# Two cross-attention layers, an int8 feed-forward, then two banded attention layers

A Trainium2 kernel in raw Bass, and a series of changes to it. Each change is traced through the code, then its result is given.

TensorE, ScalarE, VectorE and GpSimd each run one unrolled instruction stream over 1024 tokens held as eight blocks of 128, and named semaphores carry the order between the streams and much of it within them. The first cross-attention runs as 32 query chunks whose maxima pass through the four-slot buffer `mneg`. An int8 feed-forward follows, with `xq` and `hq` as its quantised operands, and then a second cross-attention in 16 units. The two banded layers run as 16 tiles: query, key and value products use banks 0 to 2 of `ps`, scores use banks 3 and 4, transposes banks 5 and 6, and projections bank 7. Their gated feed-forward is cut into eight quarters of two blocks, interleaved with the tiles and sharing banks 0 to 2 except in the last quarter, with GpSimd adding the rotary pairs and the bias rows.

## The inputs

The reference program's inputs, by name, type and shape:

~~~text
x: float32 [8, 128, 128]
ctx_1024: float32 [8, 128, 128]
mask_Bx1xSxS2_if1: int32 [8, 1, 128, 128]
mask_BxSx1_ff1: float32 [8, 128, 1]
L0_xattn_Wv: float32 [128, 128]
L0_xattn_bv: float32 [128]
L0_xattn_Wk: float32 [128, 128]
L0_xattn_bk: float32 [128]
L0_xattn_Wq: float32 [128, 128]
L0_xattn_bq: float32 [128]
L0_xattn_Wo: float32 [128, 128]
L0_xattn_bo: float32 [128]
L0_xattn_rel_emb: float32 [128, 128]
L0_ffn_clip_x: float32 [1]
L0_ffn_clip_down: float32 [1]
L0_ffn_w_gate: float32 [352, 128]
L0_ffn_w_up: float32 [352, 128]
L0_ffn_w_down: float32 [128, 352]
L1_xattn_wq_w: float32 [128, 128]
L1_xattn_wq_b: float32 [128]
L1_xattn_wk_w: float32 [128, 128]
L1_xattn_wk_b: float32 [128]
L1_xattn_wv_w: float32 [128, 128]
L1_xattn_wv_b: float32 [128]
L1_xattn_wo_w: float32 [128, 128]
L1_xattn_wo_b: float32 [128]
L1_ffn_wqkv: float32 [2, 128, 1536]
L1_ffn_q_scale: float32 [2, 64]
L1_ffn_k_scale: float32 [2, 64]
L1_ffn_wo: float32 [2, 512, 128]
L1_ffn_ln_g: float32 [2, 128]
L1_ffn_ln_b: float32 [2, 128]
L1_ffn_w1: float32 [2, 128, 682]
L1_ffn_b1: float32 [2, 682]
L1_ffn_w2: float32 [2, 341, 128]
L1_ffn_b2: float32 [2, 128]
~~~

## The kernel

This version passes the check below. Parts that the changes do not touch are left out, as marked.

~~~python
from contextlib import ExitStack
import numpy as np
import concourse.bass as bass
from concourse import mybir
F32 = mybir.dt.float32
BF16 = mybir.dt.bfloat16
I32 = mybir.dt.int32
I8 = mybir.dt.int8
ALU = mybir.AluOpType
ACT = mybir.ActivationFunctionType
AX = mybir.AxisListType
P = 128
NB = 8
T = NB * P
H, D = 16, 8
G, HG = 2, 8
LH, LD = 8, 64
FT0 = (128, 128, 96)
I0 = sum(FT0)
FT1 = (128, 128, 85)
HID = sum(FT1)
QC = 8
NCH = P // QC
RING = 4
BANKS = 6
LAG = 4
EPS = 1e-5
MASKED = -float(2 ** 66)
BANDED = -float(2 ** 100)
QMAX = 127.0
SOFT = 1.0 / float(np.sqrt(np.float32(D)))
C_IDENT, C_SHIFT, C_BAND, C_ROWMASK, C_ROT, C_BANDX, C_END = 0, 128, 256, 384, 392, 648, 648 + 128
A_WQ, A_WK, A_WV, A_WO, A_BV, A_BO, A_BQK, A_REL, A_AM, A_END = 0, 256, 512, 640, 768, 896, 1024, 1028, 1028 + 512, 1548
B_WQ, B_WK, B_WV, B_WO, B_BV, B_BO, B_BQK, B_END = 0, 128, 256, 384, 512, 640, 768, 770
Q_WG, Q_WU, Q_WD, Q_CLIP, Q_END = 0, 384, 768, 1120, 1122
# ... lines 36 to 46 left out
def second_attention_pack(wq, wk, wv, wo, bq, bk, bv, bo):
    row = lambda b: np.broadcast_to(b, (P, P))
    return np.ascontiguousarray(np.concatenate([wq, wk, wv, wo, row(bv), row(bo), bq[:, None], bk[:, None]], 1))
# ... lines 50 to 69 left out
def build(nc, x_d, ctxT_d, maskT_d, const_d, l0_d, ffn0_d, l1_d, f_d, out_d):
    with ExitStack() as stack:
        def sb(name, shape, dt=F32):
            return stack.enter_context(nc.sbuf_tensor(name, [P, *shape], dt))
        sems = {}
        def sem(name):
            if name not in sems:
                sems[name] = stack.enter_context(nc.semaphore(name))
            return sems[name]
        X = sb("X", [NB, P])
        zv = sb("zv", [D + 1 + 2 * NB * H * (D + 1)])
        Y = sb("Y", [NB, P])
        ctxT = sb("ctxT", [T])
        YT = sb("YT", [T])
# ... lines 84 to 100 left out
        RSIZE = RING * 2 * NB * QC * HG
# ... lines 102 to 108 left out
        PT = sb("PT", [HG * NB * P])
        mneg = sb("mneg", [4, 4], BF16)
        O = sb("O", [NB, P])
        OT = sb("OT", [NB, P])
# ... lines 113 to 157 left out
        Z = view(zv[:, :], 0, NB, P)
        VP0 = zv[:, :]
        ps = stack.enter_context(nc.psum_tensor("ps", [P, 8, 512], F32))
# ... lines 161 to 170 left out
        HG_ = view(big, 4096, 3, T)
        gelu = view(big, 7168, 4, 256)
        blkf = blk[:, :, :, :, :].rearrange("p a b c d -> p (a b c d)").bitcast(F32)
        OA = full[:, 3, :].rearrange("p (j c) -> p j c", j=2)
        OU = full[:, 3, 0:512].rearrange("p (j c) -> p j c", j=2)
        PA = (view(blkf, 4096, HG, NB, P), view(big, 0, HG, NB, P))
        VPAD = view(blkf, 0, D + 1 + 2 * NB * H * (D + 1))
        kblk = view(blkf, 4096, HG, NB, P)
        R = view(blkf, 0, 2, T)
        SQ = view(blkf, 4096, T)
        T2 = view(blkf, 5120, T)
        QT = view(blkf, 6144, 2, 4, P)
        KT = view(blkf, 7168, 2, 4, P)
        VL = view(blkf, 9216, 3, LH, LD)
        LOT = full[:, 0, 0:512].rearrange("p (a b) -> p a b", a=4)
# ... lines 186 to 215 left out
        def _(pe):
            mm, tr = nc.tensor.matmul, nc.tensor.transpose
            def add(out, l, r, start=False):
                return mm(out, l, r, start=start, stop=False, skip_group_check=True)
# ... lines 220 to 490 left out
            def qkv(i, lo=0, hi=3):
                l, n = divmod(i, NB)
                pe.wait_ge(sem("zT"), n // 4 + 1 if l == 0 else 3 + n // 2)
                if i == 0:
                    pe.wait_ge(sem("less_max"), G * NB - 1 if hi == 2 else G * NB)
                else:
                    pe.wait_ge(sem("qkv_read"), i)
                    pe.wait_ge(sem("rotated"), i)
                if hidden_done[0]:
                    pe.wait_ge(sem("ghid"), 3 * hidden_done[0])
                for c in range(lo, hi):
                    m = mm(ps[:, c, :], hT[:, n, :], w_f[:, l, F_QKV + 512 * c:F_QKV + 512 * (c + 1)], start=True, stop=True)
                    if c >= 1:
                        m.then_inc(sem("qk_ps") if c == 1 else sem("v_tile_ps"), 1)
            def turn_qk(i):
                pe.wait_ge(sem("rope"), i + 1)
                if i == 0:
                    pe.wait_ge(sem("o_taken"), 8)
                elif i >= 2:
                    pe.wait_ge(sem("loT"), i - 1)
                else:
                    pe.wait_ge(sem("kT"), i)
                for c in range(2):
                    for j in range(4):
                        t = tr(ps[:, 5 + c, P * j:P * (j + 1)], R[:, i % 2, P * (4 * c + j):P * (4 * c + j + 1)], ident)
                t.then_inc(sem("qkT_ps"), 1)
            def score_band(i):
                if i >= 1:
                    pe.wait_ge(sem("lexp"), 2 * i)
                for c in range(2):
                    for s in range(2):
                        d, r = 64 * s, 64 * ((s + c) % 2)
                        add(ps[d:d + 64, 3 + c, :], ident_b[r:r + 64, r:r + 64],
                            band_b[r:r + 64, c, :].rearrange("p (o k) -> p o k", o=1).to_broadcast([64, 4, P]), start=True)
            def score(i):
                score_band(i)
                score_heads(i)
            def score_heads(i):
                pe.wait_ge(sem("kT"), i + 1)
                for h in range(LH):
                    d, j = 64 * (h % 2), h // 2
                    m = add(ps[:, 3 + h % 2, P * j:P * (j + 1)], QT[d:d + 64, i % 2, j, :], KT[d:d + 64, i % 2, j, :])
                m.then_inc(sem("lscores"), 1)
            def project_o(i):
                pe.wait_ge(sem("loT"), i + 1)
                if i >= 1:
                    pe.wait_ge(sem("z"), i)
                else:
                    pe.wait_ge(sem("res_added"), 6)
                for j in range(4):
                    m = mm(ps[:, 7, 0:P], LOT[:, j, :], w_f[:, i // NB, F_WO + P * j:F_WO + P * (j + 1)],
                           start=(j == 0), stop=(j == 3))
                m.then_inc(sem("lwo_ps"), 1)
            def turn_p(i):
                if i + 1 < 2 * NB:
                    pe.wait_ge(sem("kT"), i + 2)
                for c in range(2):
                    pe.wait_ge(sem("p_norm"), 2 * i + c + 1)
                    for j in range(4):
                        t = tr(ps[:, 5 + c, P * j:P * (j + 1)], S1[:, i % 2, P * (4 * c + j):P * (4 * c + j + 1)], ident)
                    t.then_inc(sem("pT_ps"), 1)
            def weigh(i):
                pe.wait_ge(sem("qkv_read"), i + 1)
                pe.wait_ge(sem("p_turned"), 2 * i + 2)
                for h in range(LH):
                    j, c = h // 2, h % 2
                    m = mm(ps[64 * c:64 * (c + 1), 5, P * j:P * (j + 1)], VL[:, i % 3, h, :],
                           P1[:, i % 2, P * (4 * c + j):P * (4 * c + j + 1)],
                           start=(j == 0), stop=True, skip_group_check=True)
                m.then_inc(sem("lo_ps"), 1)
            def shift_tokens(i, q):
                j = q % 4
                pe.wait_ge(sem("z"), 2 * q + 2)
                pe.wait_ge(sem("lexp"), 2 * i + 1 if i < 2 * NB else 4 * NB)
                if i >= 2 * NB:
                    pe.wait_ge(sem("yT"), 6 + q)
                mm(ps[:, 3, 0:P].rearrange("p (n e) -> p n e", n=2), const[:, C_SHIFT:C_SHIFT + P],
                   Z[:, 2 * j:2 * j + 2, 64:128], start=True, stop=True).then_inc(sem("shift_ps"), 1)
            def turn_norm(i, q):
                j = q % 4
                pe.wait_ge(sem("lexp"), 2 * i + 1 if i < 2 * NB else 4 * NB)
                for n in range(2):
                    pe.wait_ge(sem("y"), 3 * NB + 2 * q + n + 1)
                    t = tr(ps[:, 3, P * n:P * (n + 1)], Y[:, 2 * j + n, :], ident)
                t.then_inc(sem("yT_ps"), 1)
            def hidden_third(q, t, first):
                l, j = divmod(q, 4)
                r = FT1[t]
                for m in range(2):
                    x = mm(ps[0:r, first + t, 256 * m:256 * (m + 1)],
                           w_f[:, l, F_W1 + HID * m + P * t:F_W1 + HID * m + P * t + r],
                           YT[:, 256 * j:256 * (j + 1)], start=(m == 0), stop=True, skip_group_check=True)
                x.then_inc(sem("w1_ps"), 1)
            def hidden_wait(i, q):
                pe.wait_ge(sem("yT"), 7 + q)
                pe.wait_ge(sem("rotated"), min(i + 3, 2 * NB))
                pe.wait_ge(sem("qkv_read"), min(i + 3, 2 * NB))
                if hidden_done[0]:
                    pe.wait_ge(sem("ghid"), 3 * hidden_done[0])
                hidden_done[0] += 1
            def hidden(i, q):
                hidden_wait(i, q)
                for t in range(3):
                    hidden_third(q, t, 0)
            def last_hidden():
                pe.wait_ge(sem("yT"), 14)
                pe.wait_ge(sem("loT"), 2 * NB)
                for t in range(3):
                    hidden_third(7, t, 4)
            def last_down():
                pe.wait_ge(sem("result"), 3)
                for t, r in enumerate(FT1):
                    pe.wait_ge(sem("ghid"), 22 + t)
                    for n in range(2):
                        m = mm(ps[:, 7, P * n:P * (n + 1)], HG_[0:r, t, P * (6 + n):P * (7 + n)],
# ... lines 606 to 608 left out
            def down(i, q):
                l, j = divmod(q, 4)
                pe.wait_ge(sem("ghid"), 3 * q + 3)
                pe.wait_ge(sem("z"), min(i - 1, 2 * NB))
                if i > 2 * NB:
                    pe.wait_ge(sem("result"), q - 4)
# ... lines 615 to 688 left out
            def quarter_down_tile(i):
# ... lines 690 to 698 left out
                if i + 1 < 2 * NB:
# ... lines 700 to 703 left out
                    score_band(i + 1)
                pe.wait_ge(sem("z_down") if q < 4 else sem("result"), q + 1 if q < 4 else q - 3)
                project_o(i - 1)
                turn_p(i)
# ... lines 708 to 710 left out
            def quarter_hidden_tile(i):
                q = (i - 4) // 2
                if i + 2 < 2 * NB:
                    qkv(i + 2, 0, 2)
                project_o(i - 1)
                if i + 2 < 2 * NB:
                    qkv(i + 2, 2, 3)
                turn_norm(i, q)
                turn_qk(i + 1)
                pe.wait_ge(sem("yT"), 7 + q)
                score_band(i + 1)
                hidden_wait(i, q)
                for t in range(3):
                    hidden_third(q, t, 0)
                turn_p(i)
                score_heads(i + 1)
                weigh(i)
            for i in range(4, 2 * NB - 2, 2):
                quarter_hidden_tile(i)
                quarter_down_tile(i + 1)
            quarter_hidden_tile(2 * NB - 2)
            shift_tokens(2 * NB - 1, 6)
            pe.wait_ge(sem("loT"), 2 * NB - 1)
            turn_p(2 * NB - 1)
            project_o(2 * NB - 2)
# ... lines 736 to 740 left out
            down(17, 5)
            hidden_wait(16, 6)
            hidden_third(6, 0, 0)
            hidden_third(6, 1, 0)
# ... lines 745 to 751 left out
        def _(dve):
            v = nc.vector
            done = [0]
            def step(i):
                i.then_inc(sem("dve_steps"), 1)
                done[0] += 1
            def settle():
                dve.wait_ge(sem("dve_steps"), done[0])
# ... lines 760 to 764 left out
            def moments(k, src, lo, hi):
                for n in range(lo, hi):
                    step(v.bn_stats(stats[:, n, :], src[:, n, :]))
                settle()
                for n in range(lo, hi):
                    step(v.bn_aggr(mv[:, n, 0:2], stats[:, n, :]))
                settle()
                v.tensor_reduce(ve[:, lo:hi], mv[:, lo:hi, 1:3], AX.X, ALU.add).then_inc(sem("ln_var"), 1)
            def normalise(k, src, dst, name, lo, hi):
                dve.wait_ge(sem("ln_var"), k + 1)
                dve.wait_ge(sem("ln_root"), k + 1)
                newton(ve[:, lo:hi], r0[:, lo:hi], nt[:, :, lo:hi], rstd[:, lo:hi])
                for n in range(lo, hi):
                    v.tensor_scalar(dst[:, n, :], src[:, n, :], mv[:, n, 0:1], rstd[:, n:n + 1],
                                    ALU.subtract, ALU.mult).then_inc(sem(name), 1)
# ... lines 780 to 808 left out
            def set_ring(c):
                if c < RING - 1:
                    step(v.tensor_copy(pairs[:, c], one_query_twice(c)))
                    settle()
                else:
                    dve.wait_ge(sem("pairs"), c - RING + 2)
                src = pairs[:, c % RING].rearrange("p m q (x o) -> p (m q) x o", x=1)
                keep = keep_b[:, :].rearrange("p (m x o) -> p m x o", m=1, o=2)
                v.tensor_tensor(ring[:, c % RING].rearrange("p b n q (x o) -> p (b n q) x o", o=2),
                                src.to_broadcast([P, 2 * NB * QC, HG // 2, 2]),
                                keep.to_broadcast([P, 2 * NB * QC, HG // 2, 2]),
                                ALU.mult).then_inc(sem("ring"), 1)
# ... lines 821 to 833 left out
            def divide(g, c):
                dve.wait_ge(sem("oa_back"), 2 * g + c + 1)
                o = ps[:, 6 + c, :].rearrange("p (x r) -> p x r", r=32)[:, :, 0:2 * (D + 1)]\
                    .rearrange("p x (k d) -> p x k d", k=2)
                r = rec[:, 4 * c:4 * c + 4, :]
                halves = r.rearrange("p n (j k) -> p (n j) k", k=2)
                step(v.reciprocal(halves, o[:, :, :, D]))
                settle()
                step(v.tensor_tensor(r, r, w_x[:, A_AM + 4 * c:A_AM + 4 * c + 4].rearrange("p (n o) -> p n o", o=1)
                                     .to_broadcast([P, 4, HG]), ALU.mult))
                settle()
                for k in range(2):
                    out = O[:, 4 * c:4 * c + 4, 64 * g:64 * (g + 1)].rearrange("p n (j k d) -> p n j k d", k=2, d=D)
                    i = v.tensor_tensor(out[:, :, :, k, :], o[:, :, k, 0:D].rearrange("p (n j) d -> p n j d", n=4),
                                        halves[:, :, k:k + 1].rearrange("p (n j) o -> p n j o", n=4).to_broadcast([P, 4, 4, D]),
                                        ALU.mult)
                    if k == 0:
                        step(i)
                i.then_inc(sem("o_norm"), 1)
            def add_projection(a, c):
                dve.wait_ge(sem("bias_added"), a + 1)
                dve.wait_ge(sem("wo_ps"), 2 * a + c + 1)
                x = X[:, 4 * c:4 * c + 4, :]
                v.tensor_tensor(x, ps[:, (2 + c, 7)[a], :].rearrange("p (n e) -> p n e", n=4), x, ALU.add)\
                    .then_inc(sem("res_added"), 1)
                dve.wait_ge(sem("res_added"), 4 * a + c + 1)
# ... lines 860 to 927 left out
            for c in range(G * NCH + LAG - 1):
                if c + RING - 1 < G * NCH:
                    if c >= 1:
                        dve.wait_ge(sem("scores"), c)
                    set_ring(c + RING - 1)
                if c >= LAG - 1:
                    k = c - LAG + 1
                    if k < G * NCH - 1:
                        dve.wait_ge(sem(f"chunk_back{k % 4}"), 16 * (k // 4 + 1))
                        turned = turned_b[:, k % 4, :, :]
                    else:
                        dve.wait_ge(sem("last_turned"), 1)
                        turned = last_turned.rearrange("p (j k) -> p j k", j=4)
                    if k >= 4:
                        dve.wait_ge(sem("shifted"), k - 3)
                    v.tensor_reduce(mneg[:, k % 4, :], turned, AX.X, ALU.max).then_inc(sem("chunk_max"), 1)
                if c == 27:
                    divide(0, 0)
                if c in (2, 3, 4):
                    settle()
                    split_query_step(c - 2)
                if c in (6, 8, 10):
# ... lines 950 to 957 left out
                    quantise_weight((18, 19, 20, 21, 22, 24, 25).index(c))
            divide(0, 1)
            divide(1, 0)
            divide(1, 1)
            add_projection(0, 0)
            moments(1, X, 0, 4)
            add_projection(0, 1)
            normalise(1, X, Y, "y", 0, 4)
            def largest_row(c):
                dve.wait_ge(sem("y"), NB + 4 * c + 4)
                step(v.tensor_reduce(ymax[:, c:c + 1], Y[:, 4 * c:4 * c + 4, :], AX.XY, ALU.max, apply_absolute_value=True))
            moments(2, X, 4, NB)
            largest_row(0)
            normalise(2, X, Y, "y", 4, NB)
            largest_row(1)
            settle()
            v.tensor_tensor(pmax[:, 0:1], ymax[:, 0:1], ymax[:, 1:2], ALU.max).then_inc(sem("pmax"), 1)
            def activation_scale(k):
                dve.wait_ge(sem("spread"), k + 1)
                step(v.tensor_reduce(gmax[:, k:k + 1], ps[:, 5, 0:P], AX.X, ALU.max))
                settle()
                step(v.tensor_scalar(asc[:, k:k + 1], gmax[:, k:k + 1], sig[:, k:k + 1], 1.0 / QMAX, ALU.mult, ALU.mult))
                settle()
                step(v.reciprocal(ainv[:, k:k + 1], asc[:, k:k + 1]))
                settle()
            activation_scale(0)
            for c in range(2):
                dve.wait_ge(sem("yT"), 3 + c)
                v.tensor_scalar(int8[:, c, :], YT[:, 512 * c:512 * (c + 1)], ainv[:, 0:1], None, ALU.mult).then_inc(sem("x_int8"), 1)
            dve.wait_ge(sem("x_int8"), 2)
            v.tensor_copy(xq[:, 512:1024], int8[:, 1, :]).then_inc(sem("xq_last"), 1)
            v.tensor_scalar(gusc[:, :], wsc[:, 0:6], asc[:, 0:1], None, ALU.mult).then_inc(sem("gu_scale"), 1)
            dve.wait_ge(sem("gu_scale"), 1)
            for u in range(6):
# ... lines 992 to 994 left out
                v.scalar_tensor_tensor(h, ps[0:r, 2 * (u % 2) + 1, :], gusc[0:r, 3 + t:4 + t], silu[0:r, u % 2, :],
                                       ALU.mult, ALU.mult).then_inc(sem("hid"), 1)
                dve.wait_ge(sem("hid"), u + 1)
                step(v.tensor_reduce(hmax[0:r, u:u + 1], h, AX.X, ALU.max, apply_absolute_value=True))
            settle()
            v.tensor_reduce(pmax[:, 1:2], hmax[:, :], AX.X, ALU.max).then_inc(sem("pmax"), 1)
            activation_scale(1)
            for c in range(2):
                for t, r in enumerate(FT0):
                    v.tensor_scalar(int8[0:r, 3 * c + t, :], HID0[0:r, t, 512 * c:512 * (c + 1)], ainv[0:r, 1:2], None, ALU.mult)\
                        .then_inc(sem("h_int8"), 1)
                if c == 0:
                    dve.wait_ge(sem("h_int8"), 3)
                    v.tensor_copy(hq[0:r, 2, 0:512], int8[0:r, 2, :]).then_inc(sem("hq_last"), 1)
            def add_feed_forward(c):
                dve.wait_ge(sem("down_ps"), c + 1)
                t = St[:, c, :].rearrange("p (n e) -> p n e", n=4)
                x = X[:, 4 * c:4 * c + 4, :]
                step(v.scalar_tensor_tensor(t, ps[:, 6 + c, :].rearrange("p (n e) -> p n e", n=4), asc[:, 1:2],
                                            sdrow[:, :].rearrange("p (o e) -> p o e", o=1).to_broadcast([P, 4, P]),
                                            ALU.mult, ALU.mult))
                settle()
                v.tensor_tensor(x, t, x, ALU.add).then_inc(sem("res_added"), 1)
                dve.wait_ge(sem("res_added"), 3 + c)
# ... lines 1019 to 1058 left out
            def rotate(i):
                l = i // NB
                dve.wait_ge(sem("squared"), i + 1)
                u = ps[:, 0:2, :].rearrange("p s (h j) -> p s h j", h=LH)
                tab = tabs[:, l, :, :, :].rearrange("p c s (o j) -> p c s o j", o=1)
                if i == 0:
                    dve.wait_ge(sem("tables"), 1)
                if i >= 2:
                    dve.wait_ge(sem("qkT_ps"), i - 1)
                if i >= 1:
                    dve.wait_ge(sem("pair_sum"), i)
                step(v.tensor_tensor(heads(R[:, i % 2, :]), u, tab[:, 0].to_broadcast([P, 2, LH, LD]), ALU.mult))
                t2 = heads(T2)
                step(v.tensor_tensor(t2[:, :, :, 0:32], u[:, :, :, 32:64],
                                     tab[:, 1, :, :, 0:32].to_broadcast([P, 2, LH, 32]), ALU.mult))
                v.tensor_tensor(t2[:, :, :, 32:64], u[:, :, :, 0:32],
                                tab[:, 1, :, :, 32:64].to_broadcast([P, 2, LH, 32]), ALU.mult)\
                    .then_inc(sem("rotated"), 1)
            def sum_squares(i):
                dve.wait_ge(sem("squared"), i + 1)
                step(v.tensor_reduce(ss_floor[:, :, 0], SQ.rearrange("p (h j) -> p h j", j=LD), AX.X, ALU.add))
                settle()
                v.tensor_reduce(ss[:, :], ss_floor[:, :, :], AX.X, ALU.max).then_inc(sem("ss"), 1)
# ... lines 1082 to 1094 left out
            def add_output(i):
                n = i % NB
                dve.wait_ge(sem("lwo_ps"), i + 1)
                if i >= NB:
                    dve.wait_ge(sem("z_down"), n // 2 + 1)
                v.tensor_tensor(Z[:, n, :], ps[:, 7, 0:P], Z[:, n, :], ALU.add).then_inc(sem("z"), 1)
            def normalise_p(i, c):
                dve.wait_ge(sem("lexp"), 2 * i + c + 1)
                r = lrec[:, 4 * c:4 * c + 4]
                step(v.reciprocal(r, lsum[:, i % 2, 4 * c:4 * c + 4]))
                settle()
                p = S1[:, i % 2, 512 * c:512 * (c + 1)].rearrange("p (h k) -> p h k", h=4)
                v.tensor_tensor(p, p, r.rearrange("p (h o) -> p h o", o=1).to_broadcast([P, 4, P]), ALU.mult)\
                    .then_inc(sem("p_norm"), 1)
            def gate_third(q, t):
                l, j = divmod(q, 4)
                r = FT1[t]
                dve.wait_ge(sem("gelu"), 3 * q + t + 1)
                v.scalar_tensor_tensor(HG_[0:r, t, 256 * j:256 * (j + 1)], ps[0:r, t + 4 * (q == 7), 0:256],
                                       w_f[0:r, l, F_B1 + t:F_B1 + t + 1], gelu[0:r, (3 * q + t) % 4, :],
                                       ALU.add, ALU.mult).then_inc(sem("ghid"), 1)
            def gate(q):
                for t in range(3):
                    gate_third(q, t)
            def add_down(q):
                j = q % 4
                dve.wait_ge(sem("z_bias"), q + 1)
                dve.wait_ge(sem("w2_ps"), q + 1)
                z = Z[:, 2 * j:2 * j + 2, :]
                v.tensor_tensor(z, ps[:, 7, 0:256].rearrange("p (n e) -> p n e", n=2), z, ALU.add)\
                    .then_inc(sem("z_down") if q < 4 else sem("result"), 1)
            def quarter_moments(q):
                dve.wait_ge(sem("halves"), q + 1)
                moments(7 + q, O, 2 * (q % 4), 2 * (q % 4) + 2)
            def quarter_rows(q):
                normalise(7 + q, O, Y, "y", 2 * (q % 4), 2 * (q % 4) + 2)
            rotate(0)
            sum_squares(0)
            divide_batch(4)
            unit_norm(0)
# ... lines 1135 to 1160 left out
            for i in range(4, 2 * NB, 2):
                largest(i)
                unit_norm(i + 1)
                quarter_rows((i - 4) // 2)
                if i + 2 < 2 * NB:
                    rotate(i + 2)
                    sum_squares(i + 2)
                add_output(i - 1)
                normalise_p(i, 0)
                normalise_p(i, 1)
                if i + 2 == 2 * NB:
                    break
                i, q = i + 1, (i - 4) // 2
                for t in range(3):
                    gate_third(q, t)
                largest(i)
# ... lines 1177 to 1200 left out
        def _(act):
            a = nc.scalar.activation
            done = [0]
            def step(i):
                i.then_inc(sem("act_steps"), 1)
                done[0] += 1
            def settle():
                act.wait_ge(sem("act_steps"), done[0])
# ... lines 1209 to 1212 left out
            def norm_root(k):
                if k == 0:
                    lo, hi = 0, NB
                elif k < 7:
                    lo, hi = 4 - 4 * (k % 2), 8 - 4 * (k % 2)
                else:
                    lo, hi = 2 * ((k - 7) % 4), 2 * ((k - 7) % 4) + 2
                act.wait_ge(sem("ln_var"), k + 1)
                root(ve[:, lo:hi], lnv[:, lo:hi], r0[:, lo:hi], "ln_root")
# ... lines 1222 to 1231 left out
            def take_output(k, c):
                act.wait_ge(sem("oT_ps"), 2 * k + c + 1)
                a(OT[:, 4 * c:4 * c + 4, :], ps[:, (c, 7)[k], :].rearrange("p (n e) -> p n e", n=4), ACT.Copy)\
                    .then_inc(sem("oT"), 1)
# ... lines 1236 to 1266 left out
            for i in range(G * NCH + LAG):
# ... lines 1268 to 1280 left out
                if i == 6:
                    act.wait_ge(sem("query_low"), 1)
                    a(part1[0:64, 0, :], high_b[0:64, :], ACT.Copy).then_inc(sem("query_split"), 1)
                if i == 7:
                    a(part1[64:128, 1, :], high_b[64:128, :], ACT.Copy).then_inc(sem("query_split"), 1)
                if i + RING < G * NCH:
                    set_pairs(i + RING)
                if i >= LAG:
                    c, q = i - LAG, (i - LAG) % NCH * QC
                    act.wait_ge(sem("shifted"), c + 1)
                    a(PA[c // NCH][:, :, :, q:q + QC], ps[:, c % BANKS, :].rearrange("p (n q h) -> p h n q", q=QC, n=NB),
                      ACT.Exp, scale=SOFT).then_inc(sem("expd"), 1)
# ... lines 1293 to 1296 left out
            take_outputs(1, 1)
            take_output(0, 0)
            take_output(0, 1)
            act.wait_ge(sem("wqT_ps"), 1)
            for m in range(2):
                a(wqT[:, m, :], ps[:, 4, 192 * m:192 * m + I0 // 2].bitcast(BF16), ACT.Copy).then_inc(sem("wqT"), 1)
            norm_root(1)
            act.wait_ge(sem("wqT_ps"), 2)
            for t, r in enumerate(FT0):
                a(wdT[0:r, t, :], ps[0:r, 5, 64 * t:64 * (t + 1)].bitcast(BF16), ACT.Copy).then_inc(sem("wqT"), 1)
            a(sdrow[:, :], ps[:, 5, 192:192 + P], ACT.Copy).then_inc(sem("wqT"), 1)
            norm_root(2)
            take_projection(4, w_x1, 0, 0, B_BQK + 1)
# ... lines 1310 to 1312 left out
            act.wait_ge(sem("x_int8"), 1)
            a(xq[:, 0:512], int8[:, 0, :], ACT.Copy).then_inc(sem("xq"), 1)
            act.wait_ge(sem("gu_scale"), 1)
            for u in range(6):
                t, r = u % 3, FT0[u % 3]
                act.wait_ge(sem("gateup"), u + 1)
                if u >= 2:
                    act.wait_ge(sem("hid"), u - 1)
                a(silu[0:r, u % 2, :], ps[0:r, 2 * (u % 2), :], ACT.Silu, scale=gusc[0:r, t:t + 1]).then_inc(sem("silu"), 1)
            nc.scalar.preload_act_table_set(roots)
            for c in range(2):
                for t, r in enumerate(FT0[0:2 + c]):
                    act.wait_ge(sem("h_int8"), 3 * c + t + 1)
                    a(hq[0:r, t, 512 * c:512 * (c + 1)], int8[0:r, 3 * c + t, :], ACT.Copy).then_inc(sem("hq"), 1)
            def take_rows1(c):
                act.wait_ge(sem("yT_ps"), 5 + c)
                a(YT[:, 512 * c:512 * (c + 1)], ps[:, 6 + c, :], ACT.Identity, bias=0.0, scale=1.0).then_inc(sem("yT"), 1)
            def take_queries1(c):
                act.wait_ge(sem("proj_ps"), 6 + c)
                a(full[:, 2, 512 * c:512 * (c + 1)], ps[:, (4, 7)[c], :], ACT.Identity, bias=w_x1[:, B_BQK:B_BQK + 1])\
                    .then_inc(sem("proj"), 1)
            norm_root(3)
            take_rows1(0)
            take_queries1(0)
            norm_root(4)
            def take_turned_z(h):
                act.wait_ge(sem("zT_ps"), h + 1)
                z = ps[:, (7, 4)[h], :].rearrange("p (n t) -> p n t", n=4)
                step(a(hT[0:64, 4 * h:4 * h + 4, :], z[0:64], ACT.Copy))
                a(hT[64:128, 4 * h:4 * h + 4, 1:P], z[64:128, :, 0:P - 1], ACT.Copy).then_inc(sem("zT"), 1)
            def take_next_z(q):
                j = q % 4
                act.wait_ge(sem("zT_ps"), 3 + q)
                z = ps[:, 4, 0:256].rearrange("p (n t) -> p n t", n=2)
                step(a(hT[0:64, 2 * j:2 * j + 2, :], z[0:64], ACT.Copy))
                a(hT[64:128, 2 * j:2 * j + 2, 1:P], z[64:128, :, 0:P - 1], ACT.Copy).then_inc(sem("zT"), 1)
            def square(i):
                act.wait_ge(sem("qk_ps"), i + 1)
                if i >= 1:
                    act.wait_ge(sem("ss"), i)
                a(SQ, ps[:, 0:2, :].rearrange("p b c -> p (b c)"), ACT.Square).then_inc(sem("squared"), 1)
            def take_v(i):
                act.wait_ge(sem("v_tile_ps"), i + 1)
                if i >= 3:
                    act.wait_ge(sem("lo_ps"), i - 2)
                a(VL[:, i % 3, :, 0:LD], ps[:, 2, :].rearrange("p (h d) -> p h d", h=LH), ACT.Copy)\
                    .then_inc(sem("qkv_read"), 1)
            def head_root(i):
                act.wait_ge(sem("ss"), i + 1)
                root(ss[:, :], lss[:, :], lr0[:, :], "root")
            def take_turned_o(i):
                act.wait_ge(sem("lo_ps"), i + 1)
                if i >= 1:
                    act.wait_ge(sem("lwo_ps"), i)
                a(LOT, ps[:, 5, :].rearrange("p (j t) -> p j t", j=4), ACT.Copy).then_inc(sem("loT"), 1)
            def take_turned_qk(i):
                act.wait_ge(sem("qkT_ps"), i + 1)
                if i >= 2:
                    act.wait_ge(sem("lscores"), i - 1)
                step(a(QT[:, i % 2, :, :], ps[:, 5, :].rearrange("p (j t) -> p j t", j=4), ACT.Copy))
                a(KT[:, i % 2, :, :], ps[:, 6, :].rearrange("p (j k) -> p j k", j=4), ACT.Copy).then_inc(sem("kT"), 1)
            def exponential_half(i, c):
                act.wait_ge(sem("lmax"), i + 1)
                if i >= 2:
                    act.wait_ge(sem("pT_ps"), 2 * (i - 1))
                for j in range(4):
                    k = 4 * c + j
                    e = a(S1[:, i % 2, P * k:P * (k + 1)], ps[:, 3 + c, P * j:P * (j + 1)], ACT.Exp,
                          bias=lneg[:, i % 2, k:k + 1], accum_out=lsum[:, i % 2, k:k + 1])
                e.then_inc(sem("lexp"), 1)
            def exponential(i):
                exponential_half(i, 0)
                exponential_half(i, 1)
            def take_turned_p(i):
                for c in range(2):
                    act.wait_ge(sem("pT_ps"), 2 * i + c + 1)
                    if i >= 2:
                        act.wait_ge(sem("lo_ps"), i - 1)
                    a(P1[:, i % 2, 512 * c:512 * (c + 1)], ps[:, 5 + c, :], ACT.Copy).then_inc(sem("p_turned"), 1)
            def take_lower_half(q):
                j = q % 4
                act.wait_ge(sem("z"), 2 * q + 2)
                step(a(O[:, 2 * j:2 * j + 2, 0:64], Z[:, 2 * j:2 * j + 2, 0:64], ACT.Copy))
            def take_shifted_half(q):
                j = q % 4
                settle()
                act.wait_ge(sem("shift_ps"), q + 1)
                a(O[:, 2 * j:2 * j + 2, 64:128], ps[:, 3, 0:P].rearrange("p (n e) -> p n e", n=2), ACT.Copy)\
                    .then_inc(sem("halves"), 1)
            def take_quarter_norm(q):
                l, j = divmod(q, 4)
                act.wait_ge(sem("yT_ps"), 7 + q)
                a(YT[:, 256 * j:256 * (j + 1)], ps[:, 3, 0:256], ACT.Identity, bias=w_f[:, l, F_LN + 1:F_LN + 2],
                  scale=w_f[:, l, F_LN:F_LN + 1]).then_inc(sem("yT"), 1)
            def take_gelu(q):
                l = q // 4
                for t, r in enumerate(FT1):
                    u = 3 * q + t
                    act.wait_ge(sem("w1_ps"), u + 1)
                    if u >= 4:
                        act.wait_ge(sem("ghid"), u - 3)
                    a(gelu[0:r, u % 4, :], ps[0:r, t + 4 * (q == 7), 256:512], ACT.Gelu,
                      bias=w_f[0:r, l, F_B1 + 3 + t:F_B1 + 4 + t]).then_inc(sem("gelu"), 1)
            def take_batch(n):
                act.wait_ge(sem("weighed1"), 2 * n + 2)
                if n >= 2:
                    act.wait_ge(sem("o_back"), n - 1)
                a(OU[:, n % 2, :], ps[:, 6, 0:2 * P], ACT.Copy).then_inc(sem("o_taken"), 1)
            U = G * NB
            for u in range(U + 1):
                if u >= 1:
                    w = u - 1
                    for c in range(2):
                        act.wait_ge(sem("turned1"), 2 * w + c + 1)
                        if w >= 2:
                            act.wait_ge(sem("weighed1"), w - 1)
                        a(P1[:, w % 2, 512 * c:512 * (c + 1)], ps[:, 4 + c, :], ACT.Copy).then_inc(sem("pt1"), 1)
                if u == 11:
                    take_output(1, 0)
# ... lines 1432 to 1436 left out
                if u == 15:
                    act.wait_ge(sem("scores1"), G * NB)
                    square(0)
                if u < U:
                    act.wait_ge(sem("less_max"), u + 1)
                    a(S1[:, u % 2, :], S1[:, u % 2, :], ACT.Exp, scale=SOFT).then_inc(sem("exp1"), 1)
                if u == 1:
                    take_rows1(1)
                if u == 3:
                    take_queries1(1)
                if u >= 3 and u % 2 == 1:
                    take_batch((u - 3) // 2)
                if u == 16:
                    take_v(0)
            head_root(0)
            square(1)
# ... lines 1453 to 1472 left out
                take_turned_p(i)
                head_root(i + 2)
                if i == 3:
                    norm_root(7)
            for i in range(4, 2 * NB, 2):
                q, more = (i - 4) // 2, i + 2 < 2 * NB
                take_turned_o(i - 1)
                exponential_half(i, 0)
                if more:
                    square(i + 2)
                exponential_half(i, 1)
                take_quarter_norm(q)
                if more:
                    take_v(i + 2)
                take_turned_qk(i + 1)
                if not more:
                    break
                head_root(i + 2)
                nc.scalar.preload_act_table(ACT.Gelu)
                take_gelu(q)
                take_turned_p(i)
                nc.scalar.preload_act_table_set(roots)
                i = i + 1
                exponential(i)
                square(i + 2)
                take_turned_o(i - 1)
                take_lower_half(q + 1)
                take_shifted_half(q + 1)
                if q < 4:
                    take_next_z(q)
                take_turned_qk(i + 1)
                take_v(i + 2)
                take_turned_p(i)
# ... lines 1506 to 1528 left out
        def _(pool):
            g_ = nc.gpsimd
            row = lambda t: t.rearrange("p (o e) -> p o e", o=1).to_broadcast([P, NB, P])
            g_.memset(VP0, 0.0).then_inc(sem("values_zeroed"), 1)
            pool.wait_ge(sem("values_zeroed"), 1)
            g_.memset(VP0[:, D + 1:].rearrange("p (r c) -> p r c", c=2 * (D + 1))[:, :, D:D + 1], 1.0)\
                .then_inc(sem("value_ones"), 1)
            def add_bias(k, bo, y):
                pool.wait_ge(sem("y"), y)
                g_.tensor_tensor(X[:, :, :], X[:, :, :], row(bo), ALU.add).then_inc(sem("bias_added"), 1)
            pool.wait_ge(sem("l0_in"), 16)
            pool.wait_ge(sem("scores"), NCH + 2)
            add_bias(0, w_x[:, A_BO:A_BO + P], NB)
            pool.wait_ge(sem("expd"), G * NCH)
            g_.memset(VPAD, 0.0).then_inc(sem("rows_zeroed"), 1)
            pool.wait_ge(sem("rows_zeroed"), 1)
            g_.memset(VPAD[:, D + 1:].rearrange("p (r c) -> p r c", c=2 * (D + 1))[:, :, D:D + 1], 1.0)\
                .then_inc(sem("rows_ones"), 1)
            pool.wait_ge(sem("proj"), 5)
            pool.wait_ge(sem("gu_scale"), 1)
            for h in range(HG):
                g_.tensor_scalar(kblk[:, h, :, :], full[:, 0, :].rearrange("p (n t) -> p n t", n=NB),
                                 const[:, C_ROWMASK + h:C_ROWMASK + h + 1], 1.0, ALU.mult, ALU.mult)\
                    .then_inc(sem("key_blocks"), 1)
            pool.wait_ge(sem("rows_scaled"), 1)
            for n in range(4, NB):
                g_.tensor_scalar(Y[:, n, :], X[:, n, :], mv[:, n, 0:1], rstd[:, n:n + 1], ALU.subtract, ALU.mult)\
                    .then_inc(sem("y"), 1)
            pool.wait_ge(sem("l1_in"), 16)
            add_bias(1, w_x1[:, B_BO:B_BO + P], 3 * NB)
            pool.wait_ge(sem("bias_added"), 2)
            g_.memset(hT[64:128, :, 0:1], 0.0).then_inc(sem("h_zeroed"), 1)
            pool.wait_ge(sem("h_zeroed"), 1)
            pool.wait_ge(sem("f_in"), 32)
            pool.wait_ge(sem("const_in"), 16)
            rot = const[:, C_ROT:C_ROT + 256].rearrange("p (s c j) -> p c s j", s=2, c=2)
            for l in range(2):
                sc = w_f[:, l, F_SC:F_SC + P].rearrange("p (s j) -> p s j", s=2)
                g_.tensor_tensor(tabs[:, l, 0, :, :], rot[:, 0], sc, ALU.mult).then_inc(sem("pool_steps"), 1)
                for k in (0, 32):
                    i = g_.tensor_tensor(tabs[:, l, 1, :, k:k + 32], rot[:, 1, :, k:k + 32], sc[:, :, 32 - k:64 - k], ALU.mult)
                    i.then_inc(sem("tables") if l == 1 and k == 32 else sem("pool_steps"), 1)
            bias_row = lambda t: t.rearrange("p (o e) -> p o e", o=1).to_broadcast([P, 2, P])
            def sum_pairs(i):
                pool.wait_ge(sem("rotated"), i + 1)
                if i >= 6 and i % 2 == 0:
                    pool.wait_ge(sem("p_norm"), 2 * (i - 2) + 2)
                g_.tensor_tensor(R[:, i % 2, :], R[:, i % 2, :], T2, ALU.add).then_inc(sem("pair_sum"), 1)
            for i in range(4):
                sum_pairs(i)
            for q in range(8):
                for i in range(4 + 2 * q, min(6 + 2 * q, 2 * NB)):
                    sum_pairs(i)
                l, j = divmod(q, 4)
                z, x = Z[:, 2 * j:2 * j + 2, :], X[:, 2 * j:2 * j + 2, :]
                pool.wait_ge(sem("halves"), q + 1)
                i = g_.tensor_tensor(z, z, bias_row(w_f[:, l, F_B2:F_B2 + P]), ALU.add)
                if l == 1:
                    i.then_inc(sem("z_bias1"), 1)
                    pool.wait_ge(sem("z_bias1"), j + 1)
                    i = g_.tensor_tensor(z, z, x, ALU.add)
                i.then_inc(sem("z_bias"), 1)
def kernel(**inputs):
# ... lines 1592 to 1617 left out
    args = [nc.dram_tensor(f"{k}_dram", a.shape, mybir.dt.from_np(a.dtype), kind="ExternalInput").ap()
            for k, a in arrays.items()]
    out = nc.dram_tensor("out_dram", (P, NB, P), F32, kind="ExternalOutput").ap()
# ... lines 1621 to 1624 left out
~~~

## The check

Each version is built for the chip and then run in the instruction-level simulator with its race detector on. The run must end, and the outputs must be finite and agree with the reference within bounds. A version can fail by a data race (a PSUM bank conflict among them), a semaphore race, a deadlock, NaN or inf, wrong values, a read of memory that it has not written, or a refusal by the build. The simulator fills memory that was never written with NaN and refuses most reads of bytes that still belong to an earlier tile.

## Change 1, to the kernel above

~~~diff
--- before.py
+++ after.py
@@ -1300,6 +1300,7 @@
             act.wait_ge(sem("wqT_ps"), 1)
             for m in range(2):
                 a(wqT[:, m, :], ps[:, 4, 192 * m:192 * m + I0 // 2].bitcast(BF16), ACT.Copy).then_inc(sem("wqT"), 1)
+            take_output(0, 1)
             norm_root(1)
             act.wait_ge(sem("wqT_ps"), 2)
             for t, r in enumerate(FT0):
@@ -1321,20 +1322,16 @@
                 a(silu[0:r, u % 2, :], ps[0:r, 2 * (u % 2), :], ACT.Silu, scale=gusc[0:r, t:t + 1]).then_inc(sem("silu"), 1)
             nc.scalar.preload_act_table_set(roots)
             for c in range(2):
-                for t, r in enumerate(FT0[0:2 + c]):
+                for t in range(2):
                     act.wait_ge(sem("h_int8"), 3 * c + t + 1)
-                    a(hq[0:r, t, 512 * c:512 * (c + 1)], int8[0:r, 3 * c + t, :], ACT.Copy).then_inc(sem("hq"), 1)
-            def take_rows1(c):
+                    a(hq[:, t, 512 * c:512 * (c + 1)], int8[:, 3 * c + t, :], ACT.Copy).then_inc(sem("hq"), 1)
+            for c in range(2):
+                norm_root(3 + c)
                 act.wait_ge(sem("yT_ps"), 5 + c)
                 a(YT[:, 512 * c:512 * (c + 1)], ps[:, 6 + c, :], ACT.Identity, bias=0.0, scale=1.0).then_inc(sem("yT"), 1)
-            def take_queries1(c):
                 act.wait_ge(sem("proj_ps"), 6 + c)
-                a(full[:, 2, 512 * c:512 * (c + 1)], ps[:, (4, 7)[c], :], ACT.Identity, bias=w_x1[:, B_BQK:B_BQK + 1])\
+                a(full[:, 2, 512 * c:512 * (c + 1)], ps[:, 4 + c, :], ACT.Identity, bias=w_x1[:, B_BQK:B_BQK + 1])\
                     .then_inc(sem("proj"), 1)
-            norm_root(3)
-            take_rows1(0)
-            take_queries1(0)
-            norm_root(4)
             def take_turned_z(h):
                 act.wait_ge(sem("zT_ps"), h + 1)
                 z = ps[:, (7, 4)[h], :].rearrange("p (n t) -> p n t", n=4)
@@ -1440,10 +1437,6 @@
                 if u < U:
                     act.wait_ge(sem("less_max"), u + 1)
                     a(S1[:, u % 2, :], S1[:, u % 2, :], ACT.Exp, scale=SOFT).then_inc(sem("exp1"), 1)
-                if u == 1:
-                    take_rows1(1)
-                if u == 3:
-                    take_queries1(1)
                 if u >= 3 and u % 2 == 1:
                     take_batch((u - 3) // 2)
                 if u == 16:
@@ -1550,10 +1543,6 @@
                 g_.tensor_scalar(kblk[:, h, :, :], full[:, 0, :].rearrange("p (n t) -> p n t", n=NB),
                                  const[:, C_ROWMASK + h:C_ROWMASK + h + 1], 1.0, ALU.mult, ALU.mult)\
                     .then_inc(sem("key_blocks"), 1)
-            pool.wait_ge(sem("rows_scaled"), 1)
-            for n in range(4, NB):
-                g_.tensor_scalar(Y[:, n, :], X[:, n, :], mv[:, n, 0:1], rstd[:, n:n + 1], ALU.subtract, ALU.mult)\
-                    .then_inc(sem("y"), 1)
             pool.wait_ge(sem("l1_in"), 16)
             add_bias(1, w_x1[:, B_BO:B_BO + P], 3 * NB)
             pool.wait_ge(sem("bias_added"), 2)
~~~

The change adds a `take_output(0, 1)` call, shortens the ScalarE `hq` copies to two per half, performs the second `YT` and query copies before the unit loop with queries read from bank `4 + c`, and drops four GpSimd normalisations of `Y`. Two things are to be checked: whether every slice of `hq` that is read has been written, and whether `y` reaches the `3 * NB` that `add_bias` awaits.

After the diff ScalarE copies `hq` blocks 0 and 1 in both halves, and VectorE still copies `hq[0:r, 2, 0:512]`. The write of `hq[0:96, 2, 512:1024]`, made before at c = 1, t = 2, is taken away and the diff puts none in its place. `turn_norm` counts `y` from `3 * NB`, so 24 increments come first; four were the dropped GpSimd ones, and `add_bias` still waits for 24. Both places are faults, but both lie in or behind the int8 feed-forward.

Earlier, ScalarE meets `take_output(0, 1)` twice, before and after the `wqT` copies. Both calls write `OT[:, 4:8, :]` from bank 1 and wait for `oT_ps` >= 2, which the first call has already seen. The other wait between them, `wqT_ps` >= 1, announces transposed weights in bank 4. Neither counts the end of the first copy; `oT` does, and ScalarE does not await it.

The second write of `OT` is unordered against the first, a data race met before either other fault. The repeat also raises `oT` a third time ahead of `take_output(1, 0)`.

Verdict: it fails with a data race.

Result: the version failed with a data race.

~~~text
RaceCondition: Single-core race (core 0)
WRITE(OT) without proper synchronization with prior op WRITE(OT) which is Activation instruction #116, but this WRITE is only synchronized with Activation instructions through #115.
Prior Instruction I-5739 : ACT Activation wait:S[oT_ps]>=2 out=[dt.float32@OT_set+512:[[1024, 128], [1, 512]]] in=[dt.float32@ps_set+512:[[4096, 128], [1, 512]], 0, 1, 0] func=ActivationFunctionType.Copy  update:S[oT]++1
Current Instruction I-5744 : ACT Activation wait:S[oT_ps]>=2 out=[dt.float32@OT_set+512:[[1024, 128], [1, 512]]] in=[dt.float32@ps_set+512:[[4096, 128], [1, 512]], 0, 1, 0] func=ActivationFunctionType.Copy  update:S[oT]++1
~~~

## Change 2, to the kernel above

~~~diff
--- before.py
+++ after.py
@@ -497,7 +497,7 @@
                     pe.wait_ge(sem("qkv_read"), i)
                     pe.wait_ge(sem("rotated"), i)
                 if hidden_done[0]:
-                    pe.wait_ge(sem("ghid"), 3 * hidden_done[0])
+                    pe.wait_ge(sem("ghid"), 3 * hidden_done[0] - (hi == 2))
                 for c in range(lo, hi):
                     m = mm(ps[:, c, :], hT[:, n, :], w_f[:, l, F_QKV + 512 * c:F_QKV + 512 * (c + 1)], start=True, stop=True)
                     if c >= 1:
@@ -541,14 +541,16 @@
                     m = mm(ps[:, 7, 0:P], LOT[:, j, :], w_f[:, i // NB, F_WO + P * j:F_WO + P * (j + 1)],
                            start=(j == 0), stop=(j == 3))
                 m.then_inc(sem("lwo_ps"), 1)
-            def turn_p(i):
+            def turn_p_half(i, c):
                 if i + 1 < 2 * NB:
                     pe.wait_ge(sem("kT"), i + 2)
-                for c in range(2):
-                    pe.wait_ge(sem("p_norm"), 2 * i + c + 1)
-                    for j in range(4):
-                        t = tr(ps[:, 5 + c, P * j:P * (j + 1)], S1[:, i % 2, P * (4 * c + j):P * (4 * c + j + 1)], ident)
-                    t.then_inc(sem("pT_ps"), 1)
+                pe.wait_ge(sem("p_norm"), 2 * i + c + 1)
+                for j in range(4):
+                    t = tr(ps[:, 5 + c, P * j:P * (j + 1)], S1[:, i % 2, P * (4 * c + j):P * (4 * c + j + 1)], ident)
+                t.then_inc(sem("pT_ps"), 1)
+            def turn_p(i):
+                turn_p_half(i, 0)
+                turn_p_half(i, 1)
             def weigh(i):
                 pe.wait_ge(sem("qkv_read"), i + 1)
                 pe.wait_ge(sem("p_turned"), 2 * i + 2)
@@ -588,10 +590,6 @@
                 if hidden_done[0]:
                     pe.wait_ge(sem("ghid"), 3 * hidden_done[0])
                 hidden_done[0] += 1
-            def hidden(i, q):
-                hidden_wait(i, q)
-                for t in range(3):
-                    hidden_third(q, t, 0)
             def last_hidden():
                 pe.wait_ge(sem("yT"), 14)
                 pe.wait_ge(sem("loT"), 2 * NB)
@@ -715,14 +713,19 @@
                 project_o(i - 1)
                 if i + 2 < 2 * NB:
                     qkv(i + 2, 2, 3)
+                turn_qk(i + 1)
                 turn_norm(i, q)
-                turn_qk(i + 1)
                 pe.wait_ge(sem("yT"), 7 + q)
+                pe.wait_ge(sem("qkv_read"), min(i + 3, 2 * NB))
+                if hidden_done[0]:
+                    pe.wait_ge(sem("ghid"), 3 * hidden_done[0])
+                hidden_third(q, 2, 0)
                 score_band(i + 1)
                 hidden_wait(i, q)
-                for t in range(3):
-                    hidden_third(q, t, 0)
-                turn_p(i)
+                hidden_third(q, 0, 0)
+                turn_p_half(i, 0)
+                hidden_third(q, 1, 0)
+                turn_p_half(i, 1)
                 score_heads(i + 1)
                 weigh(i)
             for i in range(4, 2 * NB - 2, 2):
@@ -1164,10 +1167,11 @@
                 quarter_rows((i - 4) // 2)
                 if i + 2 < 2 * NB:
                     rotate(i + 2)
+                normalise_p(i, 0)
+                normalise_p(i, 1)
+                if i + 2 < 2 * NB:
                     sum_squares(i + 2)
                 add_output(i - 1)
-                normalise_p(i, 0)
-                normalise_p(i, 1)
                 if i + 2 == 2 * NB:
                     break
                 i, q = i + 1, (i - 4) // 2
@@ -1383,12 +1387,14 @@
             def exponential(i):
                 exponential_half(i, 0)
                 exponential_half(i, 1)
+            def take_turned_half(i, c):
+                act.wait_ge(sem("pT_ps"), 2 * i + c + 1)
+                if i >= 2:
+                    act.wait_ge(sem("lo_ps"), i - 1)
+                a(P1[:, i % 2, 512 * c:512 * (c + 1)], ps[:, 5 + c, :], ACT.Copy).then_inc(sem("p_turned"), 1)
             def take_turned_p(i):
-                for c in range(2):
-                    act.wait_ge(sem("pT_ps"), 2 * i + c + 1)
-                    if i >= 2:
-                        act.wait_ge(sem("lo_ps"), i - 1)
-                    a(P1[:, i % 2, 512 * c:512 * (c + 1)], ps[:, 5 + c, :], ACT.Copy).then_inc(sem("p_turned"), 1)
+                take_turned_half(i, 0)
+                take_turned_half(i, 1)
             def take_lower_half(q):
                 j = q % 4
                 act.wait_ge(sem("z"), 2 * q + 2)
@@ -1404,15 +1410,16 @@
                 act.wait_ge(sem("yT_ps"), 7 + q)
                 a(YT[:, 256 * j:256 * (j + 1)], ps[:, 3, 0:256], ACT.Identity, bias=w_f[:, l, F_LN + 1:F_LN + 2],
                   scale=w_f[:, l, F_LN:F_LN + 1]).then_inc(sem("yT"), 1)
+            def take_gelu_third(q, t):
+                l, r, u = q // 4, FT1[t], 3 * q + t
+                act.wait_ge(sem("w1_ps"), 3 * q + ((2, 3, 1)[t] if q < 6 else t + 1))
+                if u >= 4:
+                    act.wait_ge(sem("ghid"), u - 3)
+                a(gelu[0:r, u % 4, :], ps[0:r, t + 4 * (q == 7), 256:512], ACT.Gelu,
+                  bias=w_f[0:r, l, F_B1 + 3 + t:F_B1 + 4 + t]).then_inc(sem("gelu"), 1)
             def take_gelu(q):
-                l = q // 4
-                for t, r in enumerate(FT1):
-                    u = 3 * q + t
-                    act.wait_ge(sem("w1_ps"), u + 1)
-                    if u >= 4:
-                        act.wait_ge(sem("ghid"), u - 3)
-                    a(gelu[0:r, u % 4, :], ps[0:r, t + 4 * (q == 7), 256:512], ACT.Gelu,
-                      bias=w_f[0:r, l, F_B1 + 3 + t:F_B1 + 4 + t]).then_inc(sem("gelu"), 1)
+                for t in range(3):
+                    take_gelu_third(q, t)
             def take_batch(n):
                 act.wait_ge(sem("weighed1"), 2 * n + 2)
                 if n >= 2:
@@ -1480,18 +1487,20 @@
                 exponential_half(i, 0)
                 if more:
                     square(i + 2)
+                    take_v(i + 2)
+                take_quarter_norm(q)
                 exponential_half(i, 1)
-                take_quarter_norm(q)
-                if more:
-                    take_v(i + 2)
                 take_turned_qk(i + 1)
                 if not more:
                     break
+                nc.scalar.preload_act_table(ACT.Gelu)
+                take_turned_half(i, 0)
+                take_gelu_third(q, 0)
+                take_turned_half(i, 1)
+                take_gelu_third(q, 1)
+                take_gelu_third(q, 2)
+                nc.scalar.preload_act_table_set(roots)
                 head_root(i + 2)
-                nc.scalar.preload_act_table(ACT.Gelu)
-                take_gelu(q)
-                take_turned_p(i)
-                nc.scalar.preload_act_table_set(roots)
                 i = i + 1
                 exponential(i)
                 square(i + 2)
~~~

The change issues the hidden thirds in the order 2, 0, 1, interleaves them with halves of `turn_p`, reorders the matching VectorE and ScalarE work, and lowers one `ghid` wait in `qkv`. Two things are to be checked: whether each `take_gelu_third` waits for the `w1_ps` count of its own third, and whether the `ghid` count in `qkv` covers every bank that call overwrites.

In `quarter_hidden_tile`, with q from 0 to 5, TensorE issues thirds 2, 0 and 1, raising `w1_ps` to 3q+1, 3q+2 and 3q+3. `take_gelu_third` adds `(2, 3, 1)[t]` to 3q, so t = 0 awaits 3q+2, t = 1 awaits 3q+3 and t = 2 awaits 3q+1. Quarter 6 starts with thirds 0 and 1 and `last_hidden` loops upward, matching `t + 1`. Each GELU waits for its own third.

`qkv(i + 2, 0, 2)` overwrites banks 0 and 1, which held thirds 0 and 1 of the previous quarter. VectorE gates thirds 0, 1, 2 in that order, one `ghid` each, after that third's `gelu`. With `hidden_done[0]` at 3 the wait is 8: thirds 0 and 1 of quarter 2. Bank 2 is written by `qkv(i + 2, 2, 3)`, which awaits 9. Both calls are covered.

The early `hidden_third(q, 2, 0)` reuses bank 2 after `qkv_read` reaches i+3. `take_v(i + 2)` raises it, now ahead of `take_quarter_norm(q)` on ScalarE, so nothing behind that wait is needed.

Verdict: it passes the check.

Result: the version passed the check.

## Change 3, to the kernel above

~~~diff
--- before.py
+++ after.py
@@ -932,15 +932,10 @@
                     set_ring(c + RING - 1)
                 if c >= LAG - 1:
                     k = c - LAG + 1
-                    if k < G * NCH - 1:
-                        dve.wait_ge(sem(f"chunk_back{k % 4}"), 16 * (k // 4 + 1))
-                        turned = turned_b[:, k % 4, :, :]
-                    else:
-                        dve.wait_ge(sem("last_turned"), 1)
-                        turned = last_turned.rearrange("p (j k) -> p j k", j=4)
-                    if k >= 4:
-                        dve.wait_ge(sem("shifted"), k - 3)
-                    v.tensor_reduce(mneg[:, k % 4, :], turned, AX.X, ALU.max).then_inc(sem("chunk_max"), 1)
+                    dve.wait_ge(sem(f"chunk_back{k % 4}"), 16 * (k // 4 + 1))
+                    if k >= 2:
+                        dve.wait_ge(sem("shifted"), k - 1)
+                    v.tensor_reduce(mneg[:, k % 2, :], turned_b[:, k % 4, :, :], AX.X, ALU.max).then_inc(sem("chunk_max"), 1)
                 if c == 27:
                     divide(0, 0)
                 if c in (2, 3, 4):
@@ -961,15 +956,13 @@
             divide(1, 1)
             add_projection(0, 0)
             moments(1, X, 0, 4)
+            normalise(1, X, Y, "y", 0, 4)
             add_projection(0, 1)
-            normalise(1, X, Y, "y", 0, 4)
-            def largest_row(c):
+            moments(2, X, 4, NB)
+            normalise(2, X, Y, "y", 4, NB)
+            for c in range(2):
                 dve.wait_ge(sem("y"), NB + 4 * c + 4)
                 step(v.tensor_reduce(ymax[:, c:c + 1], Y[:, 4 * c:4 * c + 4, :], AX.XY, ALU.max, apply_absolute_value=True))
-            moments(2, X, 4, NB)
-            largest_row(0)
-            normalise(2, X, Y, "y", 4, NB)
-            largest_row(1)
             settle()
             v.tensor_tensor(pmax[:, 0:1], ymax[:, 0:1], ymax[:, 1:2], ALU.max).then_inc(sem("pmax"), 1)
             def activation_scale(k):
@@ -1003,9 +996,8 @@
                 for t, r in enumerate(FT0):
                     v.tensor_scalar(int8[0:r, 3 * c + t, :], HID0[0:r, t, 512 * c:512 * (c + 1)], ainv[0:r, 1:2], None, ALU.mult)\
                         .then_inc(sem("h_int8"), 1)
-                if c == 0:
-                    dve.wait_ge(sem("h_int8"), 3)
-                    v.tensor_copy(hq[0:r, 2, 0:512], int8[0:r, 2, :]).then_inc(sem("hq_last"), 1)
+                dve.wait_ge(sem("h_int8"), 3 * c + 3)
+                v.tensor_copy(hq[0:r, 2, 512 * c:512 * (c + 1)], int8[0:r, 3 * c + 2, :]).then_inc(sem("hq_last"), 1)
             def add_feed_forward(c):
                 dve.wait_ge(sem("down_ps"), c + 1)
                 t = St[:, c, :].rearrange("p (n e) -> p n e", n=4)
~~~

The change takes every chunk's maximum from `turned_b` into two alternating slots of `mneg`, reorders the normalisations and `ymax` reductions, and has VectorE copy the third `hq` block in both halves. Two things are to be checked: whether the slot of `mneg` written for each chunk is the slot its reader uses, and whether `chunk_back3` reaches the count awaited for the last chunk.

`mneg` is declared with four slots, `[4, 4]`. The passing kernel fills slot `k % 4` for chunk k and reuses it once `shifted` reaches k - 3, so the maximum of chunk 2 exists only in slot 2 and its consumer takes it there. The diff touches only the VectorE writer: `mneg[:, k % 2, :]` puts chunks 0 and 2 in slot 0, chunks 1 and 3 in slot 1. The line that filled slots 2 and 3 no longer does. Once `chunk_max` reaches 3, the consumer of chunk 2 reads slot 2 of `mneg`, whose bytes were never written.

There are `G * NCH` = 32 chunks. For k = 31 the new line awaits `chunk_back3` >= 16 * 8 = 128. The passing kernel asks at most 112 of it, at k = 27, and takes chunk 31 from `last_turned`; the diff adds no return of chunk 31 into `turned_b`. That wait is a second fault. A third is VectorE's write of `hq[0:96, 2, 512:1024]` beside ScalarE's copy at c = 1, t = 2.

Chunk 31 and the feed-forward both come after chunk 2, so the unwritten read is met first.

Verdict: it reads memory that it has not written, or goes out of bounds.

Result: the version read memory that it had not written, or went out of bounds.

~~~text
RuntimeError: Attempt to read data for sbuf tensor mneg (id: 28) accessed memory that's uninitialized
~~~

## Change 4, on top of change 2

~~~diff
--- before.py
+++ after.py
@@ -1128,6 +1128,8 @@
                     .then_inc(sem("z_down") if q < 4 else sem("result"), 1)
             def quarter_moments(q):
                 dve.wait_ge(sem("halves"), q + 1)
+                if 1 <= q <= 5:
+                    dve.wait_ge(sem("low_half"), q)
                 moments(7 + q, O, 2 * (q % 4), 2 * (q % 4) + 2)
             def quarter_rows(q):
                 normalise(7 + q, O, Y, "y", 2 * (q % 4), 2 * (q % 4) + 2)
@@ -1505,7 +1507,6 @@
                 exponential(i)
                 square(i + 2)
                 take_turned_o(i - 1)
-                take_lower_half(q + 1)
                 take_shifted_half(q + 1)
                 if q < 4:
                     take_next_z(q)
@@ -1583,11 +1584,23 @@
                 if i >= 6 and i % 2 == 0:
                     pool.wait_ge(sem("p_norm"), 2 * (i - 2) + 2)
                 g_.tensor_tensor(R[:, i % 2, :], R[:, i % 2, :], T2, ALU.add).then_inc(sem("pair_sum"), 1)
-            for i in range(4):
+            def take_turned_o(i):
+                pool.wait_ge(sem("lo_ps"), i + 1)
+                pool.wait_ge(sem("lwo_ps"), i)
+                g_.tensor_copy(LOT, ps[:, 5, :].rearrange("p (j t) -> p j t", j=4)).then_inc(sem("loT"), 1)
+            def take_lower_half(q):
+                j = q % 4
+                pool.wait_ge(sem("z"), 2 * q + 2)
+                g_.tensor_copy(O[:, 2 * j:2 * j + 2, 0:64], Z[:, 2 * j:2 * j + 2, 0:64]).then_inc(sem("low_half"), 1)
+            for i in range(6):
                 sum_pairs(i)
             for q in range(8):
-                for i in range(4 + 2 * q, min(6 + 2 * q, 2 * NB)):
-                    sum_pairs(i)
+                if 1 <= q <= 5:
+                    i = 2 + 2 * q
+                    sum_pairs(i + 2)
+                    take_lower_half(q)
+                    sum_pairs(i + 3)
+                    pool.wait_ge(sem("low_half"), q)
                 l, j = divmod(q, 4)
                 z, x = Z[:, 2 * j:2 * j + 2, :], X[:, 2 * j:2 * j + 2, :]
                 pool.wait_ge(sem("halves"), q + 1)
~~~

The change moves `take_lower_half` for quarters 1 to 5 from ScalarE to GpSimd under a new semaphore `low_half`, rearranges the `sum_pairs` calls around it, and defines a GpSimd `take_turned_o`. Two things are to be checked: whether the `z` wait between two `sum_pairs` calls closes no cycle through `pair_sum`, and whether `low_half` and `z` order every access to the lower half of `O`.

With i = 2 + 2q, GpSimd runs `sum_pairs(i + 2)`, awaits `z` >= 2q + 2 = i, then runs `sum_pairs(i + 3)`. VectorE brings `z` to i with `add_output(i - 1)` in tile i. Ahead of it, `rotate(i + 2)` awaits `pair_sum` >= i + 2, given by `sum_pairs(i + 1)` in the round before (for q = 1, in the first six calls); of GpSimd, `rotate(i + 3)` needs only `sum_pairs(i + 2)`, issued before the wait. The sum for i + 3 is first awaited by a later tile, so no cycle closes. Six calls and then five rounds of two still cover 0 to 15.

`low_half` gains one for each of quarters 1 to 5, so value q marks quarter q's copy. `quarter_moments(q)` awaits it before reading `O`, and GpSimd awaits it before the bias addition overwrites the `Z` rows just read.

Rows of quarter 1 are rewritten at q = 5 after `z` >= 12. `add_output(11)` awaited `z_down` >= 2, and `add_down(1)` awaits `w2_ps` >= 2, behind the hidden thirds fed by `Y`, which was normalised from those rows. Quarter 4 follows `add_down(0)` through `z` >= 10. Every access is ordered; the new `take_turned_o` is never called in the printed GpSimd stream.

Verdict: it passes the check.

Result: the version passed the check.

## Change 5, on top of change 4

~~~diff
--- before.py
+++ after.py
@@ -1584,10 +1584,6 @@
                 if i >= 6 and i % 2 == 0:
                     pool.wait_ge(sem("p_norm"), 2 * (i - 2) + 2)
                 g_.tensor_tensor(R[:, i % 2, :], R[:, i % 2, :], T2, ALU.add).then_inc(sem("pair_sum"), 1)
-            def take_turned_o(i):
-                pool.wait_ge(sem("lo_ps"), i + 1)
-                pool.wait_ge(sem("lwo_ps"), i)
-                g_.tensor_copy(LOT, ps[:, 5, :].rearrange("p (j t) -> p j t", j=4)).then_inc(sem("loT"), 1)
             def take_lower_half(q):
                 j = q % 4
                 pool.wait_ge(sem("z"), 2 * q + 2)
@@ -1600,7 +1596,6 @@
                     sum_pairs(i + 2)
                     take_lower_half(q)
                     sum_pairs(i + 3)
-                    pool.wait_ge(sem("low_half"), q)
                 l, j = divmod(q, 4)
                 z, x = Z[:, 2 * j:2 * j + 2, :], X[:, 2 * j:2 * j + 2, :]
                 pool.wait_ge(sem("halves"), q + 1)
~~~

The change removes the GpSimd definition of `take_turned_o` and the GpSimd wait on `low_half` that followed `sum_pairs(i + 3)`. Two things are to be checked: whether the read of `Z` in `take_lower_half` is ordered before the bias addition that writes the same rows, and whether the `low_half` wait in `quarter_moments` orders the copy into `O` before `moments` reads it.

For q = 1, i is 4. `take_lower_half(1)` awaits `z` >= 4, reads `Z[:, 2:4, 0:64]`, a view of `zv`, and raises `low_half`. The bias addition later on the same queue writes `Z[:, 2:4, :]` in place, and now waits only for `halves` >= 2. ScalarE's `take_shifted_half(1)` gives that count after `shift_ps` >= 2, and `shift_tokens` awaits `z` >= 4, the count that merely starts the copy. Between them `sum_pairs(7)` awaits `rotated` >= 8; `rotate(7)` awaits `pair_sum` >= 7, which `sum_pairs(6)`, issued before the copy, provides. None of these waits sees the copy end, so the write of `zv` races with its read.

`quarter_moments(1)` awaits `low_half` >= 1 on VectorE, which orders the copy into `O` before `moments`. It does not hold back GpSimd's own next write.

The Trainium skill's GPSIMD page has each core finish its share of one instruction before starting the next, and both instructions use the same partitions, so the hazard that page describes, between different cores, does not arise here. The race detector asks for a semaphore, and the check fails on a data race.

Verdict: it fails with a data race.

Result: the version failed with a data race.

~~~text
RaceCondition: Single-core race (core 0)
WRITE(zv) without proper synchronization with prior op READ(zv) which is Pool instruction #39, but this WRITE is only synchronized with Pool instructions through #38.
Prior Instruction I-6782 :  PL TensorCopy wait:S[z]>=4 out=[dt.float32@O_set+256:[[1024, 128], [128, 2], [1, 64]]] in=[dt.float32@zv_set+256:[[2313, 128], [128, 2], [1, 64]]]  update:S[low_half]++1
Current Instruction I-6786 :  PL TensorTensor wait:S[halves]>=2 out=[dt.float32@zv_set+256:[[2313, 128], [1, 256]]] in=[dt.float32@zv_set+256:[[2313, 128], [1, 256]], dt.float32@w_f_set+3120:[[6756, 128], [0, 2], [1, 128]]] op=AluOpType.add  update:S[z_bias]++1
~~~

## Change 6, on top of change 4

~~~diff
--- before.py
+++ after.py
@@ -1485,7 +1485,8 @@
                     norm_root(7)
             for i in range(4, 2 * NB, 2):
                 q, more = (i - 4) // 2, i + 2 < 2 * NB
-                take_turned_o(i - 1)
+                if not more:
+                    take_turned_o(i - 1)
                 exponential_half(i, 0)
                 if more:
                     square(i + 2)
@@ -1506,7 +1507,6 @@
                 i = i + 1
                 exponential(i)
                 square(i + 2)
-                take_turned_o(i - 1)
                 take_shifted_half(q + 1)
                 if q < 4:
                     take_next_z(q)
~~~

The change limits the ScalarE call of `take_turned_o` at the head of the main loop to its last iteration and removes the call in the odd tile. Two things are to be checked: whether each `weigh` result in bank 5 of `ps` is copied into `LOT` before that bank is overwritten, and whether `loT` reaches the counts that `project_o` and `turn_qk` await.

`weigh(3)` leaves its result in bank 5 and raises `lo_ps` to 4. In the version it starts from, ScalarE's `take_turned_o(i - 1)` at i = 4 copies it into `LOT`. There `more` is true, since 6 < 16, so the call is now skipped. The next writer of bank 5, `turn_qk(5)`, awaits `loT` >= 4, so the result is not overwritten, but it is not copied either. The GpSimd `take_turned_o` is only defined; its loop never calls it.

`loT` gains one per copied tile, and the skipped copy of tile 3 was its fourth increment; the count stays at 3. In `quarter_hidden_tile(4)` TensorE issues `qkv(6, 0, 2)`, then `project_o(3)`, which awaits `loT` >= 4 and stops. Behind it stands `qkv(6, 2, 3)`, whose matmul would raise `v_tile_ps` from 6 to 7.

ScalarE goes on through `exponential_half(4, 0)` and `square(6)` to `take_v(6)`, which awaits `v_tile_ps` >= 7. TensorE waits for a copy ScalarE no longer issues in this tile, ScalarE waits for a product behind TensorE's wait, and the circle closes in a deadlock.

Verdict: it deadlocks.

Result: the version deadlocked.

~~~text
DeadlockException: Deadlock detected!
simulate(): machine quiescent with 16 timeline(s) still parked — deadlock:
  Core 0: ACT waits for PE, PE waits for ACT.
  Core 0: ACT is stuck at I-6171 (EventSemaphore, just before kernel.py:1364): v_tile_ps (Sem168) is 6 and must be >= 7.
~~~
